# A change to a kernel

A Trainium2 kernel in raw Bass. Each change is traced through the code before it is run; then its result is given, and at the end why.

## The inputs

From the reference program:

~~~python
kernel_name = 'mk_decoder_postln_d1_seqx_r4_f4fd8a'
~~~

The reference program's inputs, by name, type and shape:

~~~text
x: float32 [4, 512, 512]
fside_BxS2xS2_0: float32 [4, 512, 512]
ctx_1024: float32 [4, 512, 256]
L0_attn_Wqkv: float32 [512, 1536]
L0_attn_bqkv: float32 [1536]
L0_attn_Wo: float32 [512, 512]
L0_attn_bo: float32 [512]
L0_ffn_gate_w: float32 [16, 512]
L0_ffn_expert_bias: float32 [16]
L0_ffn_w1: float32 [16, 512, 352]
L0_ffn_w2: float32 [16, 352, 512]
L0_ffn_w3: float32 [16, 512, 352]
L0_ffn_sw1: float32 [512, 704]
L0_ffn_sw2: float32 [704, 512]
L0_ffn_sw3: float32 [512, 704]
~~~

## The kernel

This version passes the check below. Parts that the changes do not touch are left out, as marked.

~~~python
from contextlib import ExitStack
import concourse.bass as bass
from concourse import mybir
F32 = mybir.dt.float32
F32R = mybir.dt.float32r
BF16 = mybir.dt.bfloat16
I32 = mybir.dt.int32
U32 = mybir.dt.uint32
ALU = mybir.AluOpType
ACT = mybir.ActivationFunctionType
AX = mybir.AxisListType
P = 128
HEADS = 16
HD = 32
# ... lines 15 to 21 left out
TOPK = 4
NV = 5
def decoder_layer(nc, x, fside, ctxw, Wqkv, bqkv, Wo, bo, gate_w, ebias, w1, w2, w3, sw1, sw2, sw3, out):
    B, S, D = x.shape
    C = D // P
    ST = S // P
    I2 = ctxw.shape[2]
    C2 = I2 // P
    E, _, F = w1.shape
    NT = B * ST
    T = B * S
# ... lines 33 to 36 left out
    RT = (TOPK * T + (P - 1) * E) // P
# ... lines 38 to 41 left out
    with ExitStack() as ctx:
        def sb(name, shape, dt=F32, stack=ctx):
            return stack.enter_context(nc.sbuf_tensor(name, shape, dt))
        def sem(name):
            return ctx.enter_context(nc.semaphore(name))
        ident = sb("ident", [P, P])
        identb = sb("identb", [P, P], BF16)
        ones = sb("ones", [P, P])
# ... lines 50 to 78 left out
        psST = psA.enter_context(nc.psum_tensor("psST", [P, 3 * 512], F32))
        psOT = psA.enter_context(nc.psum_tensor("psOT", [P, 512], F32))
        psDEN = psA.enter_context(nc.psum_tensor("psDEN", [P, 512], F32))
# ... lines 82 to 92 left out
        s_bw = sem("s_bw")
# ... lines 94 to 103 left out
        s_pv = sem("s_pv")
        s_ot = sem("s_ot")
# ... lines 106 to 112 stand in the diff
        s_silu = sem("s_silu")
        s_x2 = sem("s_x2")
# ... lines 115 to 121 stand in the diff
            return (j + 2) % 4
        def merge(*lists):
            return [x for items in lists for x in items]
        b_steps = [("ln1",)] + quant_steps(0, C) + [("a2",)] + quant_steps(1, C2) + [("ln2",)] + [
            ("x2t", c) for c in range(C)] + [("lg",), ("lgt",), ("route",)]
        B_KINDS = {x[0] for x in b_steps}
        def step(word):
# ... lines 129 to 138 stand in the diff
            "scores:13 weigh:11 scores:14 weigh:12 weigh:13 scores:15 x2t:0 x2t:1 x2t:2 weigh:14 x2t:3 weigh:15 lg "
            "bc:0 bc:1 lgt bc:2 bc:3 route wo:0 wo:1 wo:2 wo:3 ").split()]
        assert [x for x in SEQ if x[0] in B_KINDS] == b_steps
# ... lines 142 to 152 stand in the diff
            def __init__(self, steps, start):
                self.steps, self.start, self.where, self.holder = steps, start, {}, []
                n = [0, 0, 0, 0]
                for x in steps:
                    self.where[x] = tuple(n)
                    used = TICKS.get(x[0], 0)
# ... lines 159 to 165 left out
        class At:
# ... lines 167 to 179 left out
            def let_go(self, eng, x, more=0):
                if x[0] in BY_ACT:
                    eng.wait_ge(s_afree, self.value(2, self.p.where[x][2] + more + 1))
                else:
                    eng.wait_ge(s_dfree, self.value(1, self.p.where[x][1] + more + 1))
            def bank(self, x, more=0):
                return psR[(self.p.where[x][0] + more) % NR][:, :]
            def take_bank(self, pe, x, more=0):
# ... lines 188 to 190 left out
                elif n == 0 and self.p.start[0]:
                    pe.wait_ge(s_dfree, self.value(1, 0))
                    apart(pe)
                    pe.wait_ge(s_afree, self.value(2, 0))
                return self.bank(x, more)
        A_ONLY = [x for x in SEQ if x[0] not in B_KINDS]
        first_pass = Pass(A_ONLY, (0, 0, 0, 0))
# ... lines 198 to 204 stand in the diff
        for x_ in b_steps:
            ending.append(x_)
            extra = SHARED_AFTER.get(x_, 0)
            if isinstance(extra, int):
                extra, halves = halves[:extra], halves[extra:]
            ending += ([("split", 1)] if x_ == ("s", 0) else []) + extra
        assert not halves, halves
        last_pass = Pass(ending, both_pass.end(B - 1))
        def passes(eng, walk):
            walk(first_pass.steps, 0, None, At(first_pass, None))
            with eng.Fori(1, B) as i:
                walk(both_pass.steps, i, i - 1, At(both_pass, i - 1))
            walk(last_pass.steps, None, B - 1, At(last_pass, None))
        breg = sb("breg", [P, ST * D + ST * I2 + ST * D])
        wf = breg[:, 0:ST * D].rearrange("p (i d) -> p i d", i=ST)
        h1 = breg[:, ST * D:2 * ST * D].rearrange("p (i d) -> p i d", i=ST)
        wc = breg[:, 2 * ST * D:].rearrange("p (i d) -> p i d", i=ST)
# ... lines 222 to 228 stand in the diff
        wqT = sb("wqT", [P, C, S], BF16)
        wsc_bc = sb("wsc_bc", [P, D])
        x2T = xs
# ... lines 232 to 239 left out
        epair = xs[:, 0:2, :].rearrange("p a n -> p (a n)")
        epair2 = xs[:, 2:4, :].rearrange("p a n -> p (a n)")
        amw, amx, ram, sm, rsm, wsc, rws, xsc, rxs = (sb(n, [P, 4]) for n in
                                                      ("amw", "amx", "ram", "sm", "rsm", "wsc", "rws", "xsc", "rxs"))
# ... lines 244 to 249 stand in the diff
        def sa(name, shape, dt=F32):
            return sb(name, shape, dt, stA)
# ... lines 252 to 256 left out
        xt = sa("xt", [P, ST, D])
# ... lines 258 to 268 left out
        scr_d = nc.dram_tensor("scr_d", [2 * C, 2, P, S], F32).ap()
        x_v = x.rearrange("b (i p) d -> p b i d", p=P)
        f_v = fside.rearrange("b (i p) d -> p b i d", p=P)
        c_v = ctxw.rearrange("b (i p) d -> p b i d", p=P)
        x2_v = x2_d.rearrange("(b i p) d -> p b i d", p=P, i=ST)
        wqkv_v = Wqkv.rearrange("(c p) n -> p c n", p=P)
        KOFF = [0, S, 2 * S, 2 * S - P]
# ... lines 276 to 296 left out
        def se(name, shape, dt=F32):
            return sb(name, shape, dt, stR)
# ... lines 299 to 315 left out
        FG = 2
# ... lines 317 to 330 left out
        tab = carve(0, NV * RT).rearrange("p (v j) -> p v j", v=NV)
        tok_f, pad_f = (carve((NV + q) * RT, RT) for q in range(2))
        pos = se("pos", [P, NT, E])
        offs = se("offs", [P, NT + 1, E])
        ntile = se("ntile", [P, E])
        base = se("base", [P, E])
        tend = se("tend", [P, E])
        posk = se("posk", [P, NT, TOPK])
        posk_i = se("posk_i", [P, NT, TOPK], I32)
# ... lines 340 to 347 stand in the diff
        first_f = se("first_f", [P, RT])
        stW = ctx.enter_context(ExitStack())
# ... lines 350 to 352 left out
        fin = se("fin", [P, NT, D])
        bn2 = se("bn2", [P, NT, 6])
        mv2 = se("mv2", [P, NT, 2])
        ve, rs2, nb = (se(n, [P, NT]) for n in ("ve", "rs2", "nb"))
# ... lines 357 to 385 left out
        s_whi = sem("s_whi")
        s_wlo = sem("s_wlo")
        s_w2lo = sem("s_w2lo")
# ... lines 389 to 408 left out
        def shared(eng, half, between=None):
            for n in range(MERGED, NT):
                for s in range(SH):
                    if between:
# ... lines 413 to 441 stand in the diff
                pick = lambda t: t[:, buf:buf + 1]
            else:
                pick = lambda t: t[:, bass.ds(buf, 1)]
            return [(pick(raw).rearrange("p o a n -> p (o a n)"),
                     pick(split)[:, :, 0].rearrange("p o a n -> p (o a n)"),
                     pick(split)[:, :, 1].rearrange("p o a n -> p (o a n)"))
                    for raw, split in ((w1_r, w1_s), (w3_r, w3_s), (w2_r, w2_s))]
        def tile_facts(eng, j):
            return (eng.value_load(first_i[0:1, j:j + 1], min_val=0, max_val=1),
                    eng.value_load(need_i[0:1, j:j + 1], min_val=1, max_val=E + SH),
                    eng.value_load(buf_i[0:1, j:j + 1], min_val=0, max_val=1))
# ... lines 453 to 460 left out
        def attention_over(eng):
            eng.wait_ge(s_dfree, last_pass.start[1])
            eng.wait_ge(s_x, 16 * (B + 1))
        block = ctx.enter_context(nc.Block())
        @block.sync
        def _(sp):
            def load_x(n, par):
                sp.dma_start(xg[:, par, :], xn_v[:, n]).then_inc(s_xs[par], 16)
            def expert(e, par):
                sp.wait_ge(s_wlo, 2 * (e + 1))
                apart(sp)
                sp.wait_ge(s_w2lo, e + 1)
# ... lines 473 to 478 left out
            def shared_expert(s):
                rows = sw2[s * F:(s + 1) * F, :]
# ... lines 481 to 500 left out
            with nc.allow_non_contiguous_dma(reason="a bias by rows, once"):
                sp.dma_start(bqk[:, :], bqkv[0:2 * D].rearrange("(c p) -> p c", p=P)).then_inc(s_wfirst, 16)
            sp.dma_start(xt[:, :, :], x_v[:, 0]).then_inc(s_x, 16)
# ... lines 504 to 506 left out
            sp.dma_start(bv_bc[:, :], bias_row(bqkv, 2 * D)).then_inc(s_wv, 16)
            sp.dma_start(bo_bc[:, :], bias_row(bo, 0)).then_inc(s_wlast, 16)
# ... lines 509 to 517 stand in the diff
                        apart(sp)
                    sp.dma_start(xr[:, :, :], x_v[:, bass.ds(a, 1)]).then_inc(s_xr, 16)
                if a is None:
                    sp.dma_start(sx_d[T:T + P, :], x_v[:, 0, 0]).then_inc(s_slotld, 16)
                    At(both_pass, B - 2).let_go(sp, ("qk", 2 * C - 1))
                    shared_expert(0)
                for x in steps:
                    if x == ("xt", C - 1):
# ... lines 526 to 528 left out
                        sp.dma_start(xt[:, :, :], x_v[:, bass.ds(nxt, 1)]).then_inc(s_x, 16)
                    elif x[0] == "qk" and x[1] % 2:
# ... lines 531 to 540 left out
                        for t, stack, first, second in ((2 * g, qst, (0, 1), 0), (2 * g + 1, kst, (0, 0), 1)):
                            src = scr_d[t].rearrange("v (j r) s -> v r j s", r=HD)
                            for k, v in enumerate((*first, second)):
                                sp.dma_start(stack[HD * k:HD * (k + 1), i].bitcast(F32), src[v]).then_inc(s_stk[i], 16)
# ... lines 545 to 553 left out
                    elif x == ("split", 0):
# ... lines 555 to 557 left out
                        half(x[1], x[2], x[1] % 2)
                    elif x[0] == "ln2":
# ... lines 560 to 565 stand in the diff
            with sp.Fori(1, E // 2) as e2:
                for par in range(2):
                    expert(2 * e2 + par, par)
            total = sp.value_load(fin_i[0:1, 0:1], min_val=16 * (GSTART - 1), max_val=16 * RT)
            sp.wait_ge(s_sca, total)
            for g in range(NT // FG):
                rows = slice(FG * g, FG * (g + 1))
                sp.dma_start(fin[:, rows, :], sx_v[:, rows]).then_inc(s_cin[g], 16)
            for g in range(NT // FG):
                rows = slice(FG * g, FG * (g + 1))
                sp.wait_ge(s_cy, FG * (g + 1))
                sp.dma_start(o_v[:, rows], fin[:, rows, :]).then_inc(s_out, 16)
# ... lines 578 to 587 stand in the diff
                n[0] += 1
            def cut(t, pattern, base, mult, op, v):
                pool.affine_select(out=t, in_=t, compare_op=op, fill=v, base=base, pattern=pattern,
                                   channel_multiplier=mult).then_inc(s_const, 1)
            fill(ident[:, :], 0.0)
            fill(identb[:, :], 0.0)
            fill(ones[:, :], 1.0)
# ... lines 595 to 616 left out
            for t, pat, base, mult in ((k128[:, :, :], [[0, E], [P, NT]], 0, 0), (jrow[:, :, :], [[1, P], [0, 1]], 0, 0),
# ... lines 618 to 620 left out
                pool.iota(t, pat, base=base, channel_multiplier=mult,
                          allow_small_or_imprecise_dtypes=True).then_inc(s_const, 1)
            asked = [0]
            def power(b, width, half):
                pool.wait_ge(s_powin, 4 * b + asked[0] % 4 + 1)
                pool.tensor_tensor(small[:, 8:8 + width], small[:, 0:width], half[:, 0:width], ALU.pow).then_inc(s_pow, 1)
# ... lines 627 to 635 stand in the diff
                    elif x == ("rows", 1):
                        if b is None:
                            pool.wait_ge(s_wlast, 48)
                        pool.wait_ge(s_xr, 16 * (a + 1))
                        for i in range(ST):
                            pool.tensor_tensor(xr[:, i, :], xr[:, i, :], bo_bc[:, :], ALU.add).then_inc(s_xrb, 1)
# ... lines 642 to 651 left out
            def gather(j, par):
                pool.indirect_dma_start(xg[:, par, :], None, x2_d,
                                        bass.IndirectOffsetOnAxis(ap=src_i[:, j:j + 1], axis=0)).then_inc(s_gat[par], 16)
            def scatter(j, par):
# ... lines 656 to 658 left out
                else:
                    pool.wait_ge(s_slotld, 16)
                    for q in range(2):
# ... lines 662 to 668 stand in the diff
                if not is_first(j):
                    scatter(j - 1, 1 - par)
# ... lines 671 to 674 left out
            tiles(pool, one)
            for g in range(NT // FG):
                rows = slice(FG * g, FG * (g + 1))
                pool.wait_ge(s_cv, g + 1)
                pool.tensor_tensor(rs2[:, rows], ve[:, rows], halfn[:, 0:FG], ALU.pow).then_inc(s_cp, 1)
        @block.scalar
        def _(act):
            def split(e, buf, which):
                act.wait_ge(s_w, e * 64 + 64)
                apart(act)
                for n in which:
                    raw, hi, lo = parts(buf)[n]
                    act.copy(hi, raw).then_inc(s_whi, 1)
# ... lines 688 to 693 left out
            def half(n, s, par):
                if is_last(n, NT) and s == SH - 1:
                    act.wait_ge(s_up, NH - 1)
                    split(SH, 0, UP)
# ... lines 698 to 703 left out
                        act.wait_ge(s_tab, 1)
                    high_x(n + 1, 1 - par)
# ... lines 706 to 717 stand in the diff
                    act.wait_ge(s_dn, NH)
                if_first(act, facts, split, DOWN)
                return after
# ... lines 721 to 728 left out
            def walk(steps, a, b, at):
                for x in steps:
# ... lines 731 to 752 left out
                    elif x[0] == "scores":
# ... lines 754 to 757 left out
                        for m, (lo, hi) in enumerate(((0, S), (S, PW))):
                            act.wait_ge(s_st, a * (2 * HEADS) + 2 * h + m + 1)
                            act.activation(pT[:, h % 4, lo:hi], psST[:, lo:hi], ACT.Exp, scale=SCALE).then_inc(s_exp, 1)
# ... lines 761 to 766 left out
                    elif x[0] == "split":
                        split(x[1], x[1], UP + DOWN)
                    elif x == ("lead",):
# ... lines 770 to 772 left out
                    elif x[0] == "a2":
                        at.let_go(act, ("h", 0, ST - 1))
# ... lines 775 to 781 stand in the diff
                               bias=nb[:, n:n + 1]).then_inc(s_cy, 1)
        @block.tensor
        def _(pe):
# ... lines 785 to 791 left out
            def transposed(par):
                for c in range(C):
                    mm = pe.transpose(psTX[:, c * P:(c + 1) * P], xg[:, par, c * P:(c + 1) * P], ident[:, :])
                mm.then_inc(s_tx, 1)
# ... lines 796 to 801 left out
            def up(par, buf):
                for t, w in ((psUA, w1_s), (psUB, w3_s)):
                    for c in range(C):
                        for n, (a_, b_) in enumerate(SPLIT):
                            mm = pe.matmul(t[:, 0:F], xgT[:, par, a_, c * P:(c + 1) * P], w[:, buf, b_, c, :],
                                           start=(c == 0 and n == 0), stop=(c == C - 1 and n == len(SPLIT) - 1))
                mm.then_inc(s_up, 1)
            def down(psy, buf, first=True, last_=True):
                for k, (k0, kn) in enumerate(KF):
                    for n, (a_, b_) in enumerate(SPLIT):
                        mm = pe.matmul(psy[:, :], hgT[0:kn, a_, k * P:(k + 1) * P], w2_s[0:kn, buf, b_, k, :],
                                       start=(first and k == 0 and n == 0),
                                       stop=(last_ and k == NKF - 1 and n == len(SPLIT) - 1), skip_group_check=True)
                mm.then_inc(s_dn, 1)
            def turned(h):
                pe.wait_ge(s_hm, h + 1)
                for k, (k0, kn) in enumerate(KF):
                    mm = pe.transpose(psTH[0:kn, k * P:(k + 1) * P], hg[:, k0:k0 + kn], ident[:, :])
                mm.then_inc(s_th, 1)
            def down_shared(n, s, par):
# ... lines 822 to 824 left out
                if isinstance(n, int) and n == 0:
                    pe.wait_ge(s_w2lo, s + 1)
                down(psY[0], s, s == 0, s == SH - 1)
            def half(n, s, par):
                if s == 0:
                    pe.wait_ge(s_xe, n + 1)
                if isinstance(n, int) and n == 0:
                    pe.wait_ge(s_wlo, 2 * (s + 1))
# ... lines 833 to 844 left out
            def between(n, s):
                if (n, s) == (MERGED, 1):
                    counts()
                for m in FILLS.get((n, 0) if s else (n - 1, 1), []):
                    pe.wait_ge(s_oha, TOPK * (m + 1))
                    pe.wait_ge(s_ohb, m + 1)
                    for k in range(TOPK):
                        mm = pe.matmul(psQ[:, 0:NV * RT], ohA[:, m % 2, k, :],
                                       ohB[:, m % 2, k].rearrange("p v j -> p (v j)"),
                                       start=(m == 0 and k == 0), stop=(m == NT - 1 and k == TOPK - 1))
                    mm.then_inc(s_ohm, 1)
            def registers(j):
                return (pe.value_load(need_i[0:1, j:j + 1], min_val=1, max_val=E + SH),
                        pe.value_load(buf_i[0:1, j:j + 1], min_val=0, max_val=1))
            def down_routed(j, par, regs):
                pe.wait_ge(s_ht, j + (NH + 1))
                pe.wait_ge(s_ye, NT if is_first(j) else j + (NT - 1))
# ... lines 862 to 868 stand in the diff
                if not is_last(j, RT):
# ... lines 870 to 892 stand in the diff
                return mm
            pe.wait_ge(s_const, 16)
            pe.wait_ge(s_wfirst, 32)
            for c in range(C):
                mm = pe.transpose(psOT[:, c * E:(c + 1) * E], gw[:, c * P:(c + 1) * P], ident[0:E, 0:E])
            mm.then_inc(s_gw, 1)
            pe.wait_ge(s_gwT, 3)
            def walk(steps, a, b, at):
                def transposes(t, src, c, idn=ident):
                    for i in range(ST):
                        mm = pe.transpose(t[:, i * P:(i + 1) * P], src[:, i, c * P:(c + 1) * P], idn[:, :])
                    return mm
                group = {}
                for x in steps:
# ... lines 907 to 916 left out
                    if b is None and x in (("qk", 0), ("v", 0), ("wo", 0)):
                        pe.wait_ge(*{"qk": (s_wqk, 32), "v": (s_wv, 32), "wo": (s_wlast, 48)}[kind])
                    if x == ("xt", 0):
                        pe.wait_ge(s_x, 16 * (a + 1))
                    elif x in (("qk", 0), ("h", 0, 0), ("h", 1, 0), ("wo", 0), ("lg",), ("lgt",)):
# ... lines 922 to 933 stand in the diff
                        pe.wait_ge(s_x2, b + 1)
                    elif kind == "max" and n % 4 == 0:
                        pe.wait_ge(s_stk[n // 4 % 2], 96 * (2 * a + n // 8 + 1))
                    elif kind == "scores" and n % 4 == 0:
# ... lines 938 to 940 left out
                    elif kind == "rows":
# ... lines 942 to 947 left out
                    if kind == "xt":
                        mm = transposes(t, xt, n)
                    elif kind == "qk":
                        m = n // 2 + C * (n % 2)
                        mm = product(t, [(wqkv[:, k, m * P:(m + 1) * P], xT[:, k, :]) for k in range(C)])
                    elif kind == "v":
                        mm = product(t, [(xT[:, k, n * P:(n + 1) * P], wqkv[:, k, 2 * D:3 * D]) for k in range(C)])
# ... lines 955 to 963 left out
                    elif kind == "rows":
                        mm = pe.transpose(t[0:4 * ST, 0:P], nm[:, 4 * n:4 * n + 4, :].rearrange("p h q -> p (h q)"),
                                          ident[:, :])
                    elif kind == "scores":
                        i, j = n // 4 % 2, n % 4
                        for kb in (0, 3, 1, 2):
# ... lines 970 to 974 left out
                            mm = pe.matmul(psST[:, KOFF[kb]:KOFF[kb] + P], identb[:, :], mask_kq[:, :], start=False,
                                           stop=True)
                            if kb in (0, 2):
                                mm.then_inc(s_st, 1)
                    elif kind == "weigh":
# ... lines 980 to 987 left out
                        for kb in ((1, 2, 3) if part else (0,)):
# ... lines 989 to 992 left out
                            for h, j in pair:
                                q0 = HD * quad(j)
                                mm = pe.matmul(psDEN[q0:q0 + HD, kb * P:S], hot[:, g, :], pT[:, h % 4, cols],
                                               start=(g == 0 and kb == 0), stop=(g == C - 1 and kb == ST - 1),
                                               skip_group_check=True)
                        if part:
                            mm.then_inc(s_pv, 1)
                    elif kind == "bc":
# ... lines 1001 to 1015 stand in the diff
                        mm = product(t, [(xqT[:, k, c * P:(c + 1) * P], wqT[:, k, :]) for k in range(C2 if n else C)])
                    elif kind == "x2t":
                        mm = transposes(t, x1, n)
                    elif kind == "lg":
                        mm = product(t[0:E, :], [(gwT[:, k, :], x2T[:, k, :]) for k in range(C)])
                    elif kind == "lgt":
                        for i in range(ST):
                            mm = pe.transpose(t[:, i * E:(i + 1) * E], lgT[:, i * P:(i + 1) * P], ident[0:E, 0:E])
                    if kind in ONE:
# ... lines 1025 to 1031 stand in the diff
            def link(ins):
                ins.then_inc(s_rt, 1)
                step[0] += 1
                dve.wait_ge(s_rt, step[0])
            def split(e, buf, which):
                for n in which:
                    raw, hi, lo = parts(buf)[n]
                    dve.wait_ge(s_whi, e * 3 + (n + 1))
                    apart(dve)
                    dve.tensor_tensor(lo, raw, hi.bitcast(F32), ALU.subtract).then_inc(s_wlo if n in UP else s_w2lo, 1)
# ... lines 1042 to 1078 left out
            def filled(m):
# ... lines 1080 to 1088 left out
                dve.tensor_tensor(ohB[:, m % 2],
                                  ohJ[:, :, :].rearrange("p k (o r) -> p k o r", o=1).to_broadcast([P, TOPK, NV, RT]),
                                  vals[:, m].rearrange("p k (v o) -> p k v o", o=1).to_broadcast([P, TOPK, NV, RT]),
                                  ALU.mult).then_inc(s_ohb, 1)
# ... lines 1093 to 1137 left out
            def low_x(n, par):
                dve.wait_ge(s_xhi, n + 1)
                dve.tensor_tensor(xgT[:, par, 1, :], psTX[:, :], xgT[:, par, 0, :].bitcast(F32),
                                  ALU.subtract).then_inc(s_xe, 1)
            def gated(h):
                dve.wait_ge(s_sil, h + 1)
                dve.tensor_tensor(hg[:, :], silg[:, :], psUB[:, 0:F], ALU.mult).then_inc(s_hm, 1)
            def weighted(j):
                dve.wait_ge(s_sil, j + NH + 1)
                dve.scalar_tensor_tensor(out=hg[:, :], in0=silg[:, :], scalar=cws[:, j:j + 1], in1=psUB[:, 0:F],
                                         op0=ALU.mult, op1=ALU.mult).then_inc(s_hm, 1)
            def turned(h):
# ... lines 1150 to 1152 left out
                dve.tensor_tensor(hgT[:, 1, :], psTH[:, 0:NKF * P], hgT[:, 0, :].bitcast(F32),
                                  ALU.subtract).then_inc(s_ht, 1)
# ... lines 1155 to 1162 left out
            def half(n, s, par):
                if is_last(n, NT) and s == SH - 1:
                    split(SH, 0, UP)
# ... lines 1166 to 1168 left out
                if s == 0 and not is_first(n):
                    summed(n - 1, 1 - par)
# ... lines 1171 to 1184 stand in the diff
            for i in range(2):
                dve.memset(kst[96:98, i].bitcast(F32), 1.0).then_inc(s_gwT, 1)
# ... lines 1187 to 1190 left out
            def walk(steps, a, b, at):
# ... lines 1192 to 1194 left out
                def made(ins):
                    ins.then_inc(s_dve, 1)
                    k[0] += 1
                def after():
                    dve.wait_ge(s_dve, at.ordered(x) + k[0])
                def done(ins):
                    ins.then_inc(s_dfree, 1)
# ... lines 1202 to 1208 stand in the diff
                    apart(dve)
                    for i in range(ST):
# ... lines 1211 to 1216 stand in the diff
                                                ALU.subtract, ALU.mult)
# ... lines 1218 to 1223 stand in the diff
                                           ALU.mult))
                    dve.wait_ge(s_dfree, at.freed(x) + 1)
                    made(dve.tensor_reduce(m[:, :], dst, AX.X, ALU.max, apply_absolute_value=True))
                    after()
                    made(dve.tensor_scalar(sc[:, :], m[:, :], Q_EPS, 1.0 / QMAX, ALU.max, ALU.mult))
                    after()
                    return dve.reciprocal(rc[:, :], sc[:, :])
# ... lines 1231 to 1246 left out
                def route(score_, rank_, chosen_, cwk_):
# ... lines 1248 to 1265 left out
                    link(dve.tensor_tensor(as4(epair, ST, TOPK, E), as4(epair, ST, TOPK, E), mid(cwt[:, :, :], TOPK), ALU.mult))
                    link(dve.tensor_reduce(cwk_, as4(epair, ST, TOPK, E), AX.X, ALU.add))
                for x in steps:
# ... lines 1269 to 1271 left out
                    w, cn = (I2, C2) if n else (D, C)
                    if kind == "ready":
# ... lines 1274 to 1279 stand in the diff
                        half(x[1], x[2], x[1] % 2)
                    if kind in BY_ACT or kind in ("ready", "split", "lead", "half"):
# ... lines 1282 to 1285 left out
                    if kind == "qk":
# ... lines 1287 to 1304 left out
                    elif kind == "weigh" and n == HEADS - 1:
                        dve.wait_ge(s_pv, a * (HEADS // 2) + HEADS // 2)
                        dve.reciprocal(rden[:, :], psDEN[:, :]).then_inc(s_rden, 1)
                    elif kind == "bc":
                        dve.wait_ge(s_ot, a * C + C)
                        done(dve.tensor_tensor(otu[:, n, :], otu[:, n, :], t, ALU.mult))
                    elif kind == "wo":
                        dve.wait_ge(s_xrb, ST * (a + 1))
# ... lines 1313 to 1322 stand in the diff
                        after()
                        made(dve.reciprocal(ram[:, 0:cn], amw[:, 0:cn]))
# ... lines 1325 to 1351 stand in the diff
                        done(dve.tensor_copy(wsc_bc[:, :], t))
                    elif kind == "xs":
                        made(scaled(xs[:, :, 0:w], gate_half if n else x1[:, :, :], t, amx, xsc, rxs))
                    elif kind == "xq":
                        dve.wait_ge(s_dve, at.ordered(x))
                        apart(dve)
                        dve.wait_ge(s_rfull, at.ticket(("wqt", n, cn - 1)) + 1)
                        apart(dve)
                        quantised(xs[:, :, 0:w], xq[:, :, 0:w], rxs)
                    elif kind == "h":
                        done(dve.scalar_tensor_tensor(out=h1[:, c, :], in0=t, scalar=xsc[:, c:c + 1], in1=wsc_bc[:, :],
                                                      op0=ALU.mult, op1=ALU.mult))
                    elif kind == "a2":
# ... lines 1365 to 1370 stand in the diff
                        after()
                        asked[0] = 3
                        normalise(h1, s_x2)
                    elif kind == "route":
                        at.let_go(dve, ("lgt",))
                        apart(dve)
                        dve.wait_ge(s_x2st, 16 * b + 16)
                        apart(dve)
                        rows = bass.ds(b * ST, ST)
                        dve.wait_ge(s_wlast, 48)
                        route(score[:, rows, :], rank[:, rows, :], chosen[:, rows, :], cwk[:, rows, :])
                    want = chain(x)
# ... lines 1383 to 1389 stand in the diff
                cc[0] += 1
            def centred(g):
                rows = slice(FG * g, FG * (g + 1))
                dve.wait_ge(s_cp, g + 1)
                dve.scalar_tensor_tensor(out=nb[:, rows], in0=mv2[:, rows, 0], scalar=-1.0, in1=rs2[:, rows],
                                         op0=ALU.mult, op1=ALU.mult).then_inc(s_cn, 1)
            for g in range(NT // FG):
                rows = slice(FG * g, FG * (g + 1))
# ... lines 1398 to 1404 left out
                dve.tensor_scalar(ve[:, rows], mv2[:, rows, 1], LN_EPS, None, ALU.add).then_inc(s_cv, 1)
# ... lines 1406 to 1422 left out
    for i, (shape, dtype) in enumerate(_OUTS):
# ... lines 1424 to 1429 left out
~~~

## The check

Each version is built for the chip and then run in the instruction-level simulator with its race detector on. The run must end, and the outputs must be finite and agree with the reference within bounds. A version can fail by a data race, a semaphore race, a deadlock, NaN or inf, wrong values, a read of memory that it has not written, or a refusal by the build. The simulator fills memory that was never written with NaN and refuses most reads of bytes that still belong to an earlier tile.

## Change 1, to the kernel above

~~~diff
--- before.py
+++ after.py
@@ -106,7 +106,9 @@
         s_rden = sem("s_rden")
         s_xrb = sem("s_xrb")
         s_qin = sem("s_qin")
-        s_diag = sem("s_diag")
+        s_col = sem("s_col")
+        s_wm = sem("s_wm")
+        s_xm = sem("s_xm")
         s_quant = sem("s_quant")
         s_powin = sem("s_powin")
         s_pow = sem("s_pow")
@@ -115,7 +117,7 @@
         s_x2st = sem("s_x2st")
         MERGED = 8
         def quant_steps(n, cn):
-            return ([("wtr", n, c) for c in range(cn)] + [("xtr", n, c) for c in range(cn)] + [("s", n)]
+            return ([("wtr", n), ("xtr", n), ("s", n)]
                     + [("ws", n), ("wq", n), ("wb", n)] + [("wqt", n, c) for c in range(cn)]
                     + [("xs", n), ("xq", n)] + [("xqt", n, c) for c in range(cn)] + [("h", n, i) for i in range(ST)])
         def quad(j):
@@ -129,10 +131,10 @@
             kind, *ns = word.split(":")
             return (kind, *(int(n) for n in ns))
         SEQ = [step(word) for word in (
-            "xt:0 xt:1 xt:2 ln1 xt:3 wtr:0:0 qk:0 v:0 wtr:0:1 wtr:0:2 wtr:0:3 xtr:0:0 xtr:0:1 xtr:0:2 xtr:0:3 s:0 qk:1 "
+            "xt:0 xt:1 xt:2 ln1 xt:3 qk:0 v:0 wtr:0 xtr:0 s:0 qk:1 "
             "v:1 ws:0 qk:2 wq:0 qk:3 wb:0 v:2 max:0 max:1 wqt:0:0 wqt:0:1 max:2 wqt:0:2 wqt:0:3 max:3 xs:0 qk:4 rows:0 "
             "xq:0 qk:5 v:3 scores:0 xqt:0:0 xqt:0:1 max:4 xqt:0:2 scores:1 max:5 xqt:0:3 scores:2 max:6 h:0:0 h:0:1 "
-            "h:0:2 h:0:3 weigh:0 max:7 a2 wtr:1:0 weigh:1 wtr:1:1 xtr:1:0 xtr:1:1 scores:3 s:1 rows:1 qk:6 weigh:2 "
+            "h:0:2 h:0:3 weigh:0 max:7 a2 weigh:1 wtr:1 xtr:1 scores:3 s:1 rows:1 qk:6 weigh:2 "
             "ws:1 wq:1 qk:7 scores:4 wb:1 weigh:3 wqt:1:0 max:8 scores:5 max:9 wqt:1:1 xs:1 scores:6 weigh:4 scores:7 "
             "max:10 max:11 weigh:5 xq:1 weigh:6 rows:2 weigh:7 max:12 xqt:1:0 max:13 scores:8 max:14 xqt:1:1 scores:9 "
             "max:15 h:1:0 scores:10 rows:3 h:1:1 h:1:2 weigh:8 h:1:3 scores:11 weigh:9 ln2 scores:12 weigh:10 "
@@ -142,11 +144,10 @@
         assert len(set(SEQ)) == len(SEQ)
         ONE = {"xt", "qk", "v", "rows", "bc", "wo", "wtr", "xtr", "ws", "wb", "wqt", "xs", "xqt", "h", "x2t", "lg", "lgt"}
         TICKS = {"max": ST, **dict.fromkeys(ONE, 1)}
-        CHAIN = {"rows": 1, "ln1": 11, "ln2": 12, "s": None, "ws": ST + 2, "wq": ST + 1, "xs": 3, "xq": ST + 1,
-                 "route": 24}
+        CHAIN = {"rows": 1, "ln1": 11, "ln2": 12, "s": 3, "ws": 2, "wq": ST + 1, "xs": 3, "xq": ST + 1, "route": 24}
         BY_ACT = {"xt", "wqt", "xqt", "x2t", "lg", "lgt"}
         def chain(x):
-            return {0: 3 + 2 * C, 1: 3 + 2 * C2}[x[1]] if x[0] == "s" else CHAIN.get(x[0], 0)
+            return CHAIN.get(x[0], 0)
         def apart(eng):
             eng.sem_inc(s_apart, 1)
         class Pass:
@@ -198,7 +199,7 @@
         both_pass = Pass(SEQ, first_pass.end())
         halves = [("half", n, s) for n in range(MERGED) for s in range(SH)]
         SHARED_AFTER = {
-            ("ln1",): [("split", 0)], ("wtr", 0, C - 1): [("lead",)], ("s", 0): 1, ("ws", 0): 1, ("wb", 0): 1,
+            ("ln1",): [("split", 0)], ("wtr", 0): [("lead",)], ("s", 0): 1, ("ws", 0): 1, ("wb", 0): 1,
             ("xs", 0): 1, ("xq", 0): 1, ("h", 0, ST - 1): 1, ("s", 1): 1, ("ws", 1): 1, ("wb", 1): 1,
             ("xs", 1): 1, ("xq", 1): 1, ("h", 1, ST - 1): 1, ("ln2",): 2, ("lgt",): 1, ("route",): 1}
         ending = [("ready",)]
@@ -222,7 +223,7 @@
         gwT = sb("gwT", [P, C, E])
         xr = sb("xr", [P, ST, D])
         x1 = sb("x1", [P, ST, D])
-        dg = sb("dg", [P, 2, D])
+        wm = sb("wm", [P, D])
         xs = sb("xs", [P, ST, D])
         xq = sb("xq", [P, ST, D], BF16)
         xqT = sb("xqT", [P, C, S], BF16)
@@ -244,6 +245,7 @@
         bn = sb("bn", [P, ST, 6])
         mv = sb("mv", [P, ST, 2])
         gate_half = h1[:, :, 0:I2]
+        xm = xs[:, 0, :]
         gw = h1[0:E, 0, :]
         lgT = h1[0:E, 1, :]
         stA = ctx.enter_context(ExitStack())
@@ -340,8 +342,8 @@
         lo_f = se("lo_f", [P, NT, TOPK])
         hi_f = se("hi_f", [P, NT, TOPK])
         need_f = se("need_f", [P, RT])
-        run_f = se("run_f", [P, 8])
-        run_i = se("run_i", [1, 8], I32)
+        run_f = se("run_f", [P, 16])
+        run_i = se("run_i", [1, 16], I32)
         runs_f = se("runs_f", [P, 1])
         fin_f = se("fin_f", [P, 2])
         fin_i = se("fin_i", [1, 1], I32)
@@ -413,29 +415,27 @@
                         between(n, s)
                     half(n, s, n % 2)
         MUST = TOPK * T // P
-        GROUP = 4
+        GROUP = 2
         GSTART = MUST - 1
         NG = (RT - GSTART + GROUP - 1) // GROUP
         assert (TOPK * T + (P - 1) * E) // P < RT and GSTART <= MUST
         assert GSTART + (NG - 1) * GROUP == RT - 1
-        def runs(eng, g):
-            return eng.If(eng.value_load(run_i[0:1, g:g + 1], min_val=0, max_val=1))
-        def tiles(eng, body):
-            for j in range(GSTART):
-                body(j, j % 2)
-            for g in range(NG):
-                with runs(eng, g):
-                    for j in range(GSTART + GROUP * g, min(RT, GSTART + GROUP * (g + 1))):
-                        body(j, j % 2)
-        def tiles_ahead(eng, body):
-            def span(lo, hi):
-                facts = tile_facts(eng, lo)
-                for j in range(lo, hi):
-                    facts = body(j, j % 2, facts, j + 1 < hi)
-            span(0, GSTART)
-            for g in range(NG):
-                with runs(eng, g):
-                    span(GSTART + GROUP * g, min(RT, GSTART + GROUP * (g + 1)))
+        def run_flag(eng, g):
+            return eng.value_load(run_i[0:1, g:g + 1], min_val=0, max_val=1)
+        def tiles(eng, body, state=None):
+            def group(g, flag, state):
+                with eng.If(flag):
+                    lo, hi = GSTART + GROUP * g, min(RT, GSTART + GROUP * (g + 1))
+                    following = run_flag(eng, g + 1) if g + 1 < NG else None
+                    for j in range(lo, hi):
+                        state = body(j, j % 2, state)
+                    if g + 1 < NG:
+                        group(g + 1, following, state)
+            for j in range(GSTART - 1):
+                state = body(j, j % 2, state)
+            flag = run_flag(eng, 0)
+            state = body(GSTART - 1, (GSTART - 1) % 2, state)
+            group(0, flag, state)
         UP, DOWN = [0, 1], [2]
         def parts(buf):
             if isinstance(buf, int):
@@ -509,9 +509,6 @@
             sp.dma_start(wo_s[:, :, :], Wo.rearrange("(c p) n -> p c n", p=P)).then_inc(s_wlast, 16)
             sp.dma_start(ebias_bc[:, :], ebias.rearrange("(a n) -> a n", a=1).to_broadcast([P, E])).then_inc(s_wlast, 16)
             def walk(steps, a, b, at):
-                if b is not None:
-                    sp.dma_start(wf[:, :, :], f_v[:, bass.ds(b, 1)]).then_inc(s_bw, 16)
-                    sp.dma_start(wc[:, :, :], c_v[:, bass.ds(b, 1)]).then_inc(s_bw, 16)
                 if a is not None:
                     if b is not None:
                         sp.wait_ge(s_qin, 2 * b + 1)
@@ -560,6 +557,9 @@
                         sp.wait_ge(s_x2, b + 1)
                         apart(sp)
                         sp.dma_start(x2_v[:, bass.ds(b, 1)], x1[:, :, :]).then_inc(s_x2st, 16)
+                if a is not None:
+                    sp.dma_start(wf[:, :, :], f_v[:, bass.ds(a, 1)]).then_inc(s_bw, 16)
+                    sp.dma_start(wc[:, :, :], c_v[:, bass.ds(a, 1)]).then_inc(s_bw, 16)
             passes(sp, walk)
             shared(sp, half, between)
             stored(NT - 1, (NT - 1) % 2)
@@ -578,10 +578,6 @@
             sp.wait_ge(s_out, 16 * (NT // FG))
         @block.gpsimd
         def _(pool):
-            def split(e):
-                for n, (raw_, hi, lo) in enumerate(parts(e)):
-                    pool.wait_ge(s_whi, e * 3 + (n + 1))
-                    pool.tensor_tensor(lo, raw_, hi.bitcast(F32), ALU.subtract).then_inc(s_wlo if n in UP else s_w2lo, 1)
             n = [0]
             def fill(t, v):
                 pool.memset(t, v).then_inc(s_pool_fill, 1)
@@ -627,9 +623,7 @@
                 asked[0] += 1
             def walk(steps, a, b, at):
                 for x in steps:
-                    if x[0] == "split":
-                        split(x[1])
-                    elif x[0] in ("ln1", "ln2"):
+                    if x[0] in ("ln1", "ln2"):
                         power(b, ST, halfn)
                     elif x[0] == "s":
                         power(b, C2 if x[1] else C, halfp)
@@ -662,7 +656,7 @@
                         pool.wait_ge(s_ys[q], 8 * NT)
                 pool.indirect_dma_start(sx_d, bass.IndirectOffsetOnAxis(ap=dst_i[:, j:j + 1], axis=0),
                                         yg[:, par, :], None, compute_op=ALU.add).then_inc(s_sca, 16)
-            def one(j, par):
+            def one(j, par, _):
                 if j + 2 < RT:
                     pool.wait_ge(s_tx, j + (NT + 1))
                     gather(j + 2, par)
@@ -706,12 +700,12 @@
                 if is_last(n, NT) and s == SH - 1:
                     act.wait_ge(s_dn, NH - 1)
                     split(SH, 0, DOWN)
-            def one(j, par, facts, ahead):
+            def one(j, par, facts):
                 if_first(act, facts, split, UP)
                 gate(j + NH)
                 if not is_last(j, RT):
                     high_x(j + (NT + 1), 1 - par)
-                after = tile_facts(act, j + 1) if ahead else None
+                after = tile_facts(act, j + 1) if j + 1 < RT else None
                 if not is_first(j):
                     evacuate(j - 1, 1 - par)
                 if is_first(j):
@@ -775,7 +769,7 @@
                         act.activation(gate_half, gate_half, ACT.Silu).then_inc(s_silu, 1)
             passes(act, walk)
             shared(act, half)
-            tiles_ahead(act, one)
+            tiles(act, one, tile_facts(act, 0))
             for n in range(NT):
                 act.wait_ge(s_cn, n // FG + 1)
                 act.activation(fin[:, n, :], fin[:, n, :], ACT.Identity, scale=rs2[:, n:n + 1],
@@ -862,7 +856,8 @@
                 apart(pe)
                 pe.wait_ge(s_w2lo, regs[0])
                 down(psY[par], bass.ds(regs[1], 1))
-            def one(j, par, before, regs, ahead=True):
+            def one(j, par, state):
+                before, regs = state
                 pe.wait_ge(s_wlo, regs[0] * 2)
                 pe.wait_ge(s_xe, j + (NT + 1))
                 up(par, bass.ds(regs[1], 1))
@@ -870,23 +865,11 @@
                     gathered(j + 1, 1 - par)
                 if is_first(j):
                     down_shared(NT - 1, SH - 1, 1 - par)
-                after = registers(j + 1) if ahead else None
+                after = registers(j + 1) if j + 1 < RT else None
                 if not is_first(j):
                     down_routed(j - 1, 1 - par, before)
                 turned(j + NH)
-                return after
-            def routed():
-                def span(start, par, n):
-                    before, regs = registers(start - 1), registers(start)
-                    for k in range(n):
-                        before, regs = regs, one(start + k, (par + k) % 2, before, regs, k < n - 1)
-                before, regs = None, registers(0)
-                for j in range(GSTART):
-                    before, regs = regs, one(j, j % 2, before, regs, j < GSTART - 1)
-                for g in range(NG):
-                    start = GSTART + GROUP * g
-                    with runs(pe, g):
-                        span(start, start % 2, min(GROUP, RT - start))
+                return regs, after
             def product(out_, pairs):
                 for n, (l, r) in enumerate(pairs):
                     mm = pe.matmul(out_, l, r, start=(n == 0), stop=(n == len(pairs) - 1))
@@ -922,12 +905,12 @@
                         at.let_go(pe, {"qk": ("xt", C - 1), "h": ("xqt", n, (C2 if n else C) - 1), "wo": ("bc", C - 1),
                                        "lg": ("x2t", C - 1), "lgt": ("lg",)}[kind])
                         apart(pe)
-                    elif x == ("wtr", 0, 0):
-                        pe.wait_ge(s_bw, 32 * b + 32)
-                    elif kind == "xtr" and c == 0:
-                        pe.wait_ge(s_qin, 2 * b + n + 1)
+                    elif kind == "wtr":
+                        pe.wait_ge(s_wm, 2 * b + n + 1)
+                    elif kind == "xtr":
+                        pe.wait_ge(s_xm, 2 * b + n + 1)
                     elif kind in ("ws", "wb"):
-                        pe.wait_ge(s_diag, 4 * b + 2 * n + 1 + (kind == "wb"))
+                        pe.wait_ge(s_col, 4 * b + 2 * n + 1 + (kind == "wb"))
                     elif kind in ("wqt", "xqt") and c == 0:
                         pe.wait_ge(s_quant, 4 * b + 2 * n + 1 + (kind == "xqt"))
                     elif x == ("x2t", 0):
@@ -1001,15 +984,14 @@
                         mm = product(t, [(sel[:, n, :], rden[:, :])])
                     elif kind == "wo":
                         mm = product(t, [(otu[:, k, n * P:(n + 1) * P], wo_s[:, k, :]) for k in range(C)])
-                    elif kind == "wtr":
-                        mm = transposes(t, wc if n else wf, c)
-                    elif kind == "xtr":
-                        mm = transposes(t, h1 if n else x1, c)
-                    elif kind in ("ws", "xs"):
-                        w = I2 if n else D
-                        mm = product(t[:, 0:w], [(ones[:, :], dg[:, int(kind == "xs"), 0:w])])
-                    elif kind == "wb":
-                        mm = product(t, [(ones[:, :], dg[:, 0, :])])
+                    elif kind in ("wtr", "xtr"):
+                        top = wm if kind == "wtr" else xm
+                        for m in range(C2 if n else C):
+                            mm = pe.transpose(t[:, m * P:(m + 1) * P], top[:, m * P:(m + 1) * P], ident[:, :])
+                    elif kind in ("ws", "xs", "wb"):
+                        col = {"ws": sm, "xs": rsm, "wb": wsc}[kind]
+                        for m in range(C2 if n and kind != "wb" else C):
+                            mm = pe.transpose(t[:, m * P:(m + 1) * P], col[:, m:m + 1].to_broadcast([P, P]), ident[:, :])
                     elif kind in ("wqt", "xqt"):
                         mm = transposes(t.bitcast(BF16)[:, 0:S], xq, c, identb)
                     elif kind == "h":
@@ -1025,7 +1007,7 @@
                         mm.then_inc(s_rfull, 1)
             passes(pe, walk)
             shared(pe, half, between)
-            routed()
+            tiles(pe, one, (None, registers(0)))
         @block.vector
         def _(dve):
             step = [0]
@@ -1171,14 +1153,14 @@
                 turned(SH * n + s)
                 if is_last(n, NT) and s == SH - 1:
                     split(SH, 0, DOWN)
-            def one(j, par, facts, ahead):
+            def one(j, par, facts):
                 if_first(dve, facts, split, UP)
                 weighted(j)
                 if not is_last(j, RT):
                     low_x(j + (NT + 1), 1 - par)
                 if is_first(j):
                     summed(NT - 1, 1 - par)
-                after = tile_facts(dve, j + 1) if ahead else None
+                after = tile_facts(dve, j + 1) if j + 1 < RT else None
                 turned(j + NH)
                 if_first(dve, facts, split, DOWN)
                 return after
@@ -1202,7 +1184,7 @@
                 def power():
                     asked[0] += 1
                     dve.wait_ge(s_pow, 4 * b + asked[0])
-                def normalise(r, signal):
+                def normalise(r, signal, meanwhile=None):
                     for i in range(ST):
                         made(dve.bn_stats(bn[:, i, :], r[:, i, :]))
                     after()
@@ -1211,6 +1193,8 @@
                         made(dve.bn_aggr(mv[:, i, :], bn[:, i, :]))
                     after()
                     dve.tensor_scalar(small[:, 0:ST], mv[:, :, 1], LN_EPS, None, ALU.add).then_inc(s_powin, 1)
+                    if meanwhile:
+                        meanwhile()
                     power()
                     for i in range(ST):
                         ins = dve.tensor_scalar(x1[:, i, :], r[:, i, :], mv[:, i, 0:1], small[:, 8 + i:9 + i],
@@ -1218,6 +1202,9 @@
                         if i < ST - 1:
                             made(ins)
                     ins.then_inc(signal, 1)
+                def largest(top, src, signal):
+                    dve.tensor_reduce(top[:, 0:src.shape[2]], src.rearrange("p i n -> p n i"), AX.X, ALU.max,
+                                      apply_absolute_value=True).then_inc(signal, 1)
                 def scaled(dst, src, t, m, sc, rc):
                     w = dst.shape[2]
                     done(dve.tensor_tensor(dst, src, t[:, 0:w].rearrange("p (a n) -> p a n", a=1).to_broadcast([P, ST, w]),
@@ -1274,6 +1261,8 @@
                         attention_over(dve)
                         dve.memset(psTH[:, :], 0.0).then_inc(s_zero, 1)
                         dve.memset(w2_r[F - W2K:P, :, NKF - 1, :], 0.0).then_inc(s_zero, 1)
+                    elif kind == "split":
+                        split(n, n, UP + DOWN)
                     elif kind == "lead":
                         low_x(0, 0)
                     elif kind == "half":
@@ -1313,10 +1302,16 @@
                         done(dve.tensor_tensor(xr[:, n, :], xr[:, n, :], t, ALU.add))
                     elif kind == "ln1":
                         dve.wait_ge(s_dfree, at.freed(x))
-                        normalise(xr, s_qin)
+                        dve.wait_ge(s_bw, 32 * b + 32)
+                        normalise(xr, s_qin, lambda: largest(wm, wf, s_wm))
+                        after()
+                        apart(dve)
+                        dve.wait_ge(s_qin, 2 * b + 1)
+                        largest(xm, x1, s_xm)
                     elif kind in ("wtr", "xtr"):
                         am = amw if kind == "wtr" else amx
-                        done(dve.tensor_reduce(am[:, c:c + 1], t, AX.X, ALU.max, apply_absolute_value=True))
+                        done(dve.tensor_reduce(am[:, 0:cn], t[:, 0:w].rearrange("p (m j) -> p m j", m=cn), AX.X, ALU.max,
+                                               apply_absolute_value=True))
                     elif kind == "s":
                         dve.wait_ge(s_dfree, at.freed(x))
                         made(dve.tensor_scalar(amw[:, 0:cn], amw[:, 0:cn], Q_EPS, None, ALU.max))
@@ -1325,27 +1320,17 @@
                         after()
                         dve.scalar_tensor_tensor(out=small[:, 0:cn], in0=amx[:, 0:cn], scalar=Q_EPS, in1=ram[:, 0:cn],
                                                  op0=ALU.max, op1=ALU.mult).then_inc(s_powin, 1)
+                        if n == 0:
+                            largest(wm, wc, s_wm)
                         dve.wait_ge(s_pow, 4 * b + n + 2)
                         made(dve.tensor_scalar(sm[:, 0:cn], small[:, 8:8 + cn], Q_EPS, None, ALU.max))
                         after()
-                        made(dve.reciprocal(rsm[:, 0:cn], sm[:, 0:cn]))
-                        after()
-                        for i, f in enumerate((sm, rsm)):
-                            for m in range(cn):
-                                ins = dve.tensor_scalar(dg[:, i, m * P:(m + 1) * P], ident[:, :], f[:, m:m + 1], None,
-                                                        ALU.mult)
-                                if i == 0 or m < cn - 1:
-                                    made(ins)
-                        ins.then_inc(s_diag, 1)
+                        dve.reciprocal(rsm[:, 0:cn], sm[:, 0:cn]).then_inc(s_col, 1)
                     elif kind == "ws":
-                        made(scaled(xs[:, :, 0:w], wc[:, :, :] if n else wf[:, :, :], t, amw, wsc, rws))
-                        for i in range(ST):
-                            ins = dve.tensor_scalar(dg[:, 0, i * P:(i + 1) * P], ident[:, :], wsc[:, i:i + 1], None,
-                                                    ALU.mult)
-                            if i < ST - 1:
-                                made(ins)
-                        ins.then_inc(s_diag, 1)
+                        scaled(xs[:, :, 0:w], wc[:, :, :] if n else wf[:, :, :], t, amw, wsc, rws).then_inc(s_col, 1)
                     elif kind == "wq":
+                        dve.wait_ge(s_col, 4 * b + 2 * n + 2)
+                        apart(dve)
                         dve.wait_ge(s_dve, at.ordered(x))
                         quantised(xs[:, :, 0:w], xq[:, :, 0:w], rws)
                     elif kind == "wb":
@@ -1365,6 +1350,7 @@
                         dve.wait_ge(s_silu, b + 1)
                         dve.tensor_tensor(gate_half, gate_half, h1[:, :, I2:D], ALU.mult).then_inc(s_qin, 1)
                         dve.wait_ge(s_qin, 2 * b + 2)
+                        largest(xm, gate_half, s_xm)
                     elif kind == "ln2":
                         dve.wait_ge(s_dfree, at.freed(x))
                         made(dve.tensor_tensor(h1[:, :, :], h1[:, :, :], x1[:, :, :], ALU.add))
@@ -1383,7 +1369,7 @@
                     assert k[0] == want, (x, k[0], want)
             passes(dve, walk)
             shared(dve, half, between)
-            tiles_ahead(dve, one)
+            tiles(dve, one, tile_facts(dve, 0))
             cc = [0]
             def counted(ins):
                 ins.then_inc(s_cc, 1)
~~~

### Trace

1. The diff, hunk by hunk.
   - Semaphores: `s_diag` leaves; `s_col`, `s_wm`, `s_xm` arrive.
   - `quant_steps`, `SEQ`, `CHAIN`, `SHARED_AFTER`: `wtr` and `xtr` become one step per n.
   - Buffers: `dg` (4096 bytes per partition) leaves, `wm` (2048) arrives; `xm` is a view `xs[:, 0, :]`; `run_f` and `run_i` grow from 8 to 16.
   - `GROUP` goes from 4 to 2; `tiles` nests its Ifs and carries state; `tiles_ahead` and `routed` leave.
   - SP: the loads of `wf` and `wc` move from the start of pass b to the end of pass a.
   - Pool: `split` leaves. DVE takes it over.
   - PE: `wtr`/`xtr` transpose `wm`/`xm`; `ws`/`xs`/`wb` transpose a broadcast column of `sm`/`rsm`/`wsc`.
   - DVE: `largest`, a `meanwhile` hook, and new counts in `s`, `ws`, `wq`, `a2`.

2. Does the step list agree with `assert ... == b_steps`? SEQ's b part reads ln1, wtr:0, xtr:0, s:0, ws:0, wq:0, wb:0, wqt 0 to 3, xs, xq, xqt 0 to 3, h 0 to 3, a2, wtr:1, xtr:1, s:1, and so on. `quant_steps` gives the same order, and the key `("wtr", 0)` exists for the lead.

3. Chain counts. ln1: 4 stats + 4 aggr + 3 = 11, with neither `largest` counted through `made`. s: `amw`, `ram`, `sm` = 3, and `rsm` signals `s_col`. ws: `scaled` makes 2 and its reciprocal signals `s_col`. xs: 2 + 1 = 3. All match `CHAIN`.

4. Values of the column maximum. `largest(wm, wf)` gives wm[p, n] as the maximum over i. PE puts wm[p, mP+q] at t[q, mP+p], and the reduce over "(m j)" gives am[q, m]. That is the maximum over all 512 rows for column mP+q, as the four transposes gave. For n = 1, w = I2 and cn = C2, and PE writes exactly C2 blocks, so no unwritten column is read.

5. Values of the broadcasts. The old product of ones with a diagonal gave f[q, m] at column mP+q on every partition. The transpose of `col[:, m:m+1].to_broadcast([P, P])` gives col[p, m] at mP+p on every row. `ws` and `xs` use C2 blocks for n = 1; `wb` always uses C, which covers `wsc`'s four row tiles. C = 4 as D = HEADS*HD = 512, and the `amw` columns number 4. Operands are SBUF fp32, output is one 2 KiB bank. A zero step along the free dimension keeps partitions on dim 0, the placement that the Trainium skill's "SBUF — State Buffer" page asks of an operand.

6. Can `s_col` be mismatched? For b: s0 makes 4b+1, ws0 4b+2, s1 4b+3, ws1 4b+4. PE waits 4b+2n+1 for ws and one more for wb; DVE's wq waits 4b+2n+2 before it reads `rws`. `sm` is covered by the `after()` before the `rsm` reciprocal, `wsc` by the one inside `scaled`. PE's xs reads `rsm` after its own ws wait.

7. `s_wm` and `s_xm`. b = 0: ln1 makes each 1, s0 makes `s_wm` 2, a2 makes `s_xm` 2; PE waits 2b+n+1. Is `wm` overwritten too early? In s0, `largest(wm, wc)` follows DVE's consumption of wtr 0 through `s_rfull`, so PE has read it. In the next ln1, wtr 1 was likewise consumed.

8. `xm` overlays `xs`, which is also `x2T` and `epair`. At ln1 of b+1: PE's lg read of `x2T` precedes the lgt that route waits for with `let_go(dve, ("lgt",))`, and route's DVE uses end in `link` waits. At a2: the last reader of `xs` is xq 0, which signals `s_quant`, PE's xqt waits for it, and the h products come back by `s_rfull`. The next write, ws's `scaled`, waits for a PE result later than xtr. Ordered on both sides.

9. Is `x1` complete when `largest(xm, x1)` reads it? A same-engine read after write needs a semaphore, according to the Trainium skill's "VectorE: DVE Perf Modes". Three tiles are covered by `after()` with k = 11, the fourth by `dve.wait_ge(s_qin, 2 * b + 1)`. In a2 the read of `gate_half` follows the wait for 2b+2.

10. Moved loads. First pass: a = 0 loads batch 0, `s_bw` 32. Pass i: DVE in ln1 waits 32(i-1)+32 = 32i, then the end loads batch i. Last pass b = B-1 waits 32B, and nothing more is loaded. Could a load overwrite `wf` or `wc` in use? SP has passed `sp.wait_ge(s_x2, b + 1)` at ln2; DVE's `scaled` reads were waited for through `s_dfree`, and the `largest` reads through `s_wm`, PE and `s_rfull`. No increment of the next load can reach the old wait. Deadlock? SP's early wait on `s_qin` 2b+1 needs ln1, which needs only loads issued in the pass before.

11. `split` on DVE. Parts 0, 1, 2 wait `s_whi` e*3+1 to e*3+3, with the same increments as Pool's. ACT's split 0 needs shared weights that SP starts loading at the head of the last pass, or at SP's own split step; nothing printed there needs a later DVE step. Lead follows wtr 0 on all engines. The unpacking of n in the DVE walk is left out, yet `("s", n)` already uses it with two entries.

12. Tiles. The old assert needs RT-GSTART = 1 mod 4, so it is odd and GROUP 2 also satisfies it. With E = 16 and 17 tiles, NG = 9, above the old width of 8 and below 16. The flags' computation and the total in `fin_i` are left out. Nesting changes nothing if flags fall monotonically. State: PE returns `(regs, after)`, so down_routed of j-1 gets its own registers, also across groups. The last executed tile loads facts for j+1 under `j + 1 < RT`, inside the table. Pool's `_` is None.

13. Registers for nine nested Ifs: each level keeps a flag and the facts carried in its state; their allocation is not visible. The unrolled first GSTART tiles already load facts tile after tile, so dead values must be reusable.

14. Weighing: no printed line yields a fault. The riskiest new access is the `xm` overlay in `xs`, closed by the `s_quant`/`s_rfull` and lgt chains. The remaining doubt is the unseen flag and total arithmetic for GROUP 2 and the nesting depth. The version is expected to pass.

Verdict before the run: it passes the check (chance of passing: 80 in 100).

### Result

The version passed the check. It also gave the right result on a Trainium2 chip.

## Why change 1 passed

A near version deadlocked:

~~~text
DeadlockException: Deadlock detected!
simulate(): machine quiescent with 40 timeline(s) still parked — deadlock:
  core 0 I-12047: parked on SemWait { wait: SyncWait { sync_type: semaphore, id: 156, ant_name: Some("s_xe"), wait_mode: sem_ge_imm, wait_value: Some(1), wait_reg: None }, receive_overhead_ns: 12 }
  core 0 I-1972: parked on SemWait { wait: SyncWait { sync_type: semaphore, id: 158, ant_name: Some("s_up"), wait_mode: sem_ge_imm, wait_value: Some(1), wait_reg: None }, receive_overhead_ns: 8 }
[cut]
~~~

From that version to this one:

~~~diff
--- before.py
+++ after.py
@@ -200,5 +200,5 @@
         halves = [("half", n, s) for n in range(MERGED) for s in range(SH)]
         SHARED_AFTER = {
-            ("ln1",): [("split", 0)], ("wtr", 0, C - 1): [("lead",)], ("s", 0): 1, ("ws", 0): 1, ("wb", 0): 1,
+            ("ln1",): [("split", 0)], ("wtr", 0): [("lead",)], ("s", 0): 1, ("ws", 0): 1, ("wb", 0): 1,
             ("xs", 0): 1, ("xq", 0): 1, ("h", 0, ST - 1): 1, ("s", 1): 1, ("ws", 1): 1, ("wb", 1): 1,
             ("xs", 1): 1, ("xq", 1): 1, ("h", 1, ST - 1): 1, ("ln2",): 2, ("lgt",): 1, ("route",): 1}
~~~

The easiest thing to break was the `("lead",)` step. The change turns the C steps `("wtr", 0, c)` into one `("wtr", 0)`, while `SHARED_AFTER` still has to hang `("lead",)` on a step that exists. The lookup is `SHARED_AFTER.get(x_, 0)`, so a stale key inserts nothing and raises nothing. `assert not halves` counts only halves, and every key that carries a number of halves stayed valid.

In the near version the key was `("wtr", 0, C - 1)`. No such step exists, so `("lead",)` was in no engine's list. The vector engine never ran `low_x(0, 0)`, which increments `s_xe`. The tensor engine's first half waits `pe.wait_ge(s_xe, n + 1)`, that is 1. The message shows a wait for `s_xe` at 1 and a wait for `s_up` at 1. `up` comes after the first, so the second likely follows from it; the message does not name the engines.

The passing line `("wtr", 0): [("lead",)]` restores the producer. The rule comes from the code: a step that feeds a semaphore and is inserted through `SHARED_AFTER` must be reached through a key that matches a real step. The moved loads are waited for by `dve.wait_ge(s_bw, 32 * b + 32)` before they are read, and overwrite `wf` and `wc` only after `sp.wait_ge(s_x2, b + 1)`; the last tile of `x1` is kept safe by `dve.wait_ge(s_qin, 2 * b + 1)` before `largest(xm, x1, s_xm)`.

The trace in hindsight. The forecast was right. Step 2 decided the point that the near version broke, in one clause: the key `("wtr", 0)` exists for the lead. Step 11 adds that lead follows wtr 0 on all engines, though neither says what its absence would do. Steps 3, 6, 7 and 10 recount correctly: 11, 3, 2 and 3 chained increments, `s_col` from 4b+1 to 4b+4, `s_wm` and `s_xm` at 2b+n+1, `s_bw` at 32i in pass i. Step 12 rests on left-out lines that finish `RT`; step 13 rests on unseen register allocation. The result settles those doubts for this build and input: the nested Ifs built, and the flags and totals worked, in the simulator and on the chip.

To carry over. When steps of a schedule are merged or renamed, check every table keyed by the old step tuples, above all one read with `.get(x_, 0)`, and confirm that each step which increments a waited semaphore still enters the list.
